# A change to a kernel

A Trainium2 kernel in raw Bass for eight cores. Each change is traced through the code before it is run; then its result is given, and at the end why.

## The inputs

From the reference program:

~~~python
kernel_name = 'mk_sandwich_d1_jaxref_1024_3f47c7'
~~~

The reference program's inputs, by name, type and shape, before any split over the cores:

~~~text
L0_attn_x: float32 [16, 2048, 1024]
L0_attn_Wq: float32 [1024, 1024]
L0_attn_Wk: float32 [1024, 1024]
L0_attn_Wv: float32 [1024, 1024]
L0_attn_Wo: float32 [1024, 1024]
L0_attn_W_gamma: float32 [16]
L0_attn_b_gamma: float32 [16]
L0_attn_W_lambda: float32 [16]
L0_attn_b_lambda: float32 [16]
L0_ffn_ln1_w: float32 [1024]
L0_ffn_ln1_b: float32 [1024]
L0_ffn_w1: float32 [4096, 1024]
L0_ffn_b1: float32 [4096]
L0_ffn_ln2_w: float32 [4096]
L0_ffn_ln2_b: float32 [4096]
L0_ffn_w2: float32 [1024, 4096]
L0_ffn_b2: float32 [1024]
~~~

## The kernel

This version passes the check below. Parts that the changes do not touch are left out, as marked.

~~~python
import numpy as np
import ml_dtypes
import concourse.bass as bass
import concourse.mybir as mybir
from concourse.bass_utils import run_bass_kernel_spmd
from contextlib import ExitStack
F32 = mybir.dt.float32
BF16 = mybir.dt.bfloat16
I16 = mybir.dt.int16
F16 = mybir.dt.float16
F8 = mybir.dt.float8e4
AF = mybir.ActivationFunctionType
ALU = mybir.AluOpType
AX = mybir.AxisListType
D = 1024
H = 16
DK = 64
HID = 4096
CH = 128
MAGIC = 1536.0
BIGM = 12582912.0
PAIR = 2
PT = PAIR * CH
class Lane:
    def __init__(self, eng):
        self.eng = eng
        self.sent = {}
        self.tail = None
    def done(self, inst, sem):
        inst.then_inc(sem, 1)
        self.sent[sem.name] = self.sent.get(sem.name, 0) + 1
        self.tail = (sem, self.sent[sem.name])
    def settle(self):
        if self.tail is not None:
            self.eng.wait_ge(self.tail[0], self.tail[1])
def build_program(n_seq, n_chunks):
    T = n_chunks * CH
    NTOK = n_seq * T
    NTT = n_seq * n_chunks
    NP = NTT // PAIR
    nc = bass.Bass("TRN2", target_bir_lowering=False)
    xd = nc.dram_tensor("x", [NTOK, D], F32, kind="ExternalInput").ap()
    wT_d = [nc.dram_tensor(nm, [D, D], F32, kind="ExternalInput").ap()
            for nm in ("wkT", "wqT", "wvT", "woT")]
    w1T_d = nc.dram_tensor("w1T", [D, HID], F32, kind="ExternalInput").ap()
    w2T_d = nc.dram_tensor("w2T", [HID, D], F32, kind="ExternalInput").ap()
    gl_d = nc.dram_tensor("gl", [4, H], F32, kind="ExternalInput").ap()
    ln_d = nc.dram_tensor("lnp", [4, HID], F32, kind="ExternalInput").ap()
    b1_d = nc.dram_tensor("b1", [1, HID], F32, kind="ExternalInput").ap()
    b2_d = nc.dram_tensor("b2", [1, D], F32, kind="ExternalInput").ap()
    identb_d = nc.dram_tensor("identb", [128, 128], BF16, kind="ExternalInput").ap()
    tri_d = nc.dram_tensor("tri", [128, 128], F32, kind="ExternalInput").ap()
    yd = nc.dram_tensor("y", [NTOK, D], F32, kind="ExternalOutput").ap()
    qw1_s = nc.dram_tensor("qw1s", [D, HID], F8, kind="Internal").ap()
    qw2_s = nc.dram_tensor("qw2s", [HID, D], F8, kind="Internal").ap()
    x2_d = nc.dram_tensor("x2s", [NTOK, D], F32, kind="Internal").ap()
    lt_d = nc.dram_tensor("lts", [NP, 32 * CH], F32, kind="Internal").ap()
    pt_d = nc.dram_tensor("pts", [NP, 2, 2, 8, CH], F32, kind="Internal").ap()
    es = ExitStack()
    def sb(name, shape, dt, stack=es):
        return stack.enter_context(nc.sbuf_tensor("s_" + name, shape, dt))
    def pt(stack, name, shape, dt=F32):
        return stack.enter_context(nc.psum_tensor(name, shape, dt))
    def sem(name):
        return es.enter_context(nc.semaphore("m_" + name))
# ... lines 66 to 73 left out
    QB = [pt(p1, "QBa", [128, 512]), pt(p1, "QBb", [128, 512])]
    AY = pt(p1, "AY", [128, 1024])
    KO = pt(p1, "KO", [128, 1024])
    TB = pt(p1, "TB", [128, 1024], BF16)
    DS = pt(p1, "DS", [128, 512])
    def sb1(name, shape, dt):
        return sb(name, shape, dt, p1)
    wsb = [sb1(n, [128, 8 * D], BF16) for n in ("wk", "wq", "wv", "wo")]
    wk_sb, wq_sb, wv_sb, wo_sb = wsb
    xnT = [sb1("xnT%d" % i, [128, 8 * PT], BF16) for i in range(3)]
    wst = [sb1("wst%d" % i, [128, 1024], F32) for i in range(6)]
    xin = [sb1("xin0", [128, D], F32), sb1("xin1", [128, D], F32)]
    ksq = sb1("ksq", [128, D], F32)
    wqo = [sb1("wqo%d" % i, [128, 1024], F8) for i in range(4)]
    Ktok = [sb1("Ktok%d" % i, [128, PAIR * D], BF16) for i in range(3)]
    Eb = [sb1("E%d" % i, [128, H * CH], F32) for i in range(3)]
    QV = [sb1("QV%d" % i, [128, 8 * 2 * PT], BF16) for i in range(2)]
    tri = sb1("tri", [128, 128], F32)
    w2x = sb1("w2x", [128, 64], F32)
    b2g = sb1("b2g", [128, 64], F32)
    glb = sb1("glb", [128, 4 * H], F32)
    xres = [sb1("xres0", [128, D], F32), sb1("xres1", [128, D], F32)]
    xn = [sb1("xn0", [128, D], BF16), sb1("xn1", [128, D], BF16)]
    Pb = [sb1("Pb%d" % i, [128, 8 * CH], F32) for i in range(2)]
    Qp = sb1("Qp", [128, 8 * CH], BF16)
    Ab = sb1("Ab", [128, H * CH], BF16)
    Vw = sb1("Vw", [128, D], BF16)
    Yfm = sb1("Yfm", [128, D], BF16)
    Sf = sb1("Sf", [128, 512], F32)
    Sbf = sb1("Sbf", [128, D], BF16)
    absacc = sb1("absacc", [128, 64], F32)
    wsum = sb1("wsum", [128, 2], F32)
    ltp = sb1("ltp", [32, 2 * CH], F32)
    ssq = sb1("ssq", [128, 64], F32)
    ksm = sb1("ksm", [128, 64], F32)
    lns = sb1("lns", [128, 32], F32)
    rnk = sb1("rnk", [128, 32], F32)
    kbar = sb1("kbar", [128, 32], F32)
    zg = sb1("zg", [128, 64], F32)
    lz = sb1("lz", [128, 64], F32)
    lr = sb1("lr", [128, 32], F32)
    rho = sb1("rho", [128, 32], F32)
    omr = sb1("omr", [128, 32], F32)
# ... lines 117 to 129 left out
    TP = [pt(p2, "TPa", [128, 1024], F16), pt(p2, "TPb", [128, 1024], F16)]
    def sb2(name, shape, dt):
        return sb(name, shape, dt, p2)
    w1r = sb2("w1r", [128, 8 * HID], F8)
    w2r = sb2("w2r", [128, 32 * D], F8)
    b1x = sb2("b1x", [128, HID], BF16)
    ln1w = sb2("ln1w", [128, D], F16)
# ... lines 137 to 152 left out
    gsq = sb2("gsq", [128, 2 * 4], F32)
    xq = sb2("xq", [128, 6 * D], F32)
    b2x = sb2("b2x", [128, D], F32)
    gel = [sb2("gel0", [128, HID], F16), sb2("gel1", [128, HID], F16)]
    qhfm = sb2("qhfm", [128, HID], BF16)
    fout = sb2("fout", [128, D], F32)
    junk = sb2("junk", [128, 1024], F16)
    p2.close()
    const_in = sem("const_in")
    glb_in = sem("glb_in")
    wst_in = [sem("wst_in%d" % i) for i in range(6)]
    fw_in = [sem("fw_in%d" % i) for i in range(6)]
    wqo_st = [sem("wqo_st%d" % i) for i in range(4)]
    x_in = [sem("x_in%d" % i) for i in range(2)]
    xres_in = [sem("xres_in%d" % i) for i in range(2)]
    x2_st = [sem("x2_st%d" % i) for i in range(2)]
    ltp_st = sem("ltp_st")
    e_in = [sem("e_in%d" % i) for i in range(3)]
    p_in = [sem("p_in%d" % i) for i in range(2)]
    rows_in = sem("rows_in")
    bias_in = sem("bias_in")
    w1_in = [sem("w1_in%d" % i) for i in range(4)]
    w2_in = [sem("w2_in%d" % i) for i in range(4)]
    xq_in = [sem("xq_in%d" % i) for i in range(6)]
    y_st = [sem("y_st%d" % i) for i in range(6)]
    vec_step = sem("vec_step")
    vec_const = sem("vec_const")
    wcast_v = sem("wcast_v")
    v_in = sem("v_in")
    nmr_in = sem("nmr_in")
    kred_done = sem("kred_done")
    gmax = sem("gmax")
    gz_ready = sem("gz_ready")
    lr_ready = sem("lr_ready")
    om_ready = sem("om_ready")
    bias_ready = sem("bias_ready")
    a_done = sem("a_done")
    t_free = sem("t_free")
    qp_ready = sem("qp_ready")
    sf_done = sem("sf_done")
    v_out = sem("v_out")
    fw_abs_v = sem("fw_abs_v")
    fw_q = sem("fw_q")
    wsum_ready = sem("wsum_ready")
    th_ready = sem("th_ready")
    act_step = sem("act_step")
    fw_abs_s = sem("fw_abs_s")
    wcast_s = sem("wcast_s")
    cen_ready = sem("cen_ready")
    xn_ready = sem("xn_ready")
    ksq_done = sem("ksq_done")
    k_out = sem("k_out")
    qv_out = sem("qv_out")
    yfm_out = sem("yfm_out")
    exp_done = sem("exp_done")
# ... lines 208 to 246 left out
    def fw_src(n):
        if n < 32:
            return w1T_d[(n // 4) * 128:(n // 4 + 1) * 128, (n % 4) * 1024:(n % 4 + 1) * 1024]
        return w2T_d[(n - 32) * 128:(n - 31) * 128, :]
    def fw_dst(n):
        if n < 32:
            return qw1_s[(n // 4) * 128:(n // 4 + 1) * 128, (n % 4) * 1024:(n % 4 + 1) * 1024]
        return qw2_s[(n - 32) * 128:(n - 31) * 128, :]
    sum_at = {c: list(range(5 * (c - 1), min(64, 5 * c))) for c in range(1, 14)}
    Q0, Q1 = 14, 29
    round_mid, round_end, clip_mid, clip_end = {}, {}, {}, {}
    for c in range(Q0, Q1 + 1):
        n = 4 * (c - Q0)
        round_mid[c] = list(range(max(0, n - 1), n + 2))
        round_end[c] = [n + 2] if c < Q1 else [n + 2, n + 3]
        clip_mid[c] = list(range(max(0, n - 2), n))
        clip_end[c] = [n, n + 1] if c < Q1 else list(range(n, n + 4))
    def summed_by_vector(n):
        return n % 4 == 0
    def carried(c):
        return c - c // n_chunks
    def xt_at(c):
        return c + 1 if c < 6 else 2 * c - 4
    def vw_at(c):
        return 7 + c + min(c, NTT - 6)
    stage = wst + [Eb[2]]
    def stage_tile(n):
        return stage[n % 6][:, 0:1024]
    def quad(ap, half, par):
        return ap[:, half * 1024:(half + 1) * 1024].rearrange(
            "p (j two t) -> p j two t", two=2, t=CH)[:, :, par, :]
    def row4(ap):
        return ap.rearrange("p (j t) -> p j t", t=CH)
    def sync_program():
        q = nc.sync
        q.dma_start(identb[:], identb_d).then_inc(const_in, 16)
        q.dma_start(tri[:], tri_d).then_inc(const_in, 16)
        q.dma_start(glb[:], gl_d.rearrange("a b -> (a b)").rearrange("(o n) -> o n", o=1)
                    .broadcast_to([128, 64])).then_inc(glb_in, 16)
        def load_x(c):
            if c >= 2:
                q.wait_ge(xn_ready, c - 1)
            q.dma_start(xin[c % 2][:], xd[c * CH:(c + 1) * CH, :]).then_inc(x_in[c % 2], 16)
        def load_w(lo, hi):
            for n in range(lo, hi):
                if n >= 6:
                    if n - 6 >= 24:
                        q.wait_ge(wcast_s, 12 + n - 6 - 23)
                    elif n % 2 == 0:
                        q.wait_ge(wcast_v, (n - 6) // 2 + 1)
                    else:
                        q.wait_ge(wcast_s, (n - 6) // 2 + 1)
                q.dma_start(stage_tile(n), wT_d[n // 8][(n % 8) * 128:(n % 8 + 1) * 128, :]
                            ).then_inc(wst_in[n % 6], 16)
        def store_gates(p):
            q.wait_ge(ltp_ready, p + 1)
            q.dma_start(lt_d[p].rearrange("(r t) -> r t", t=CH), ltp[:, 0:CH]).then_inc(ltp_st, 16)
            for i in range(2):
                q.dma_start(pt_d[p, i].rearrange("hp a t -> a hp t"),
                            ltp[i * 16:(i + 1) * 16, CH:2 * CH]).then_inc(ltp_st, 16)
            q.wait_ge(ltp_st, 48 * (p + 1))
        def spread_e(c):
            p, i = c // 2, c % 2
            if c >= 3:
                q.wait_ge(a_done, 4 * (c - 2))
                q.wait_ge(t_free, vw_at(c - 3))
            q.dma_start(Eb[c % 3][:], lt_d[p:p + 1, i * 16 * CH:(i + 1) * 16 * CH]
                        .broadcast_to([128, 16 * CH])).then_inc(e_in[c % 3], 16)
        def spread_p(c):
            p, i = c // 2, c % 2
            if c >= 2:
                q.wait_ge(qp_ready, carried(c - 2))
                q.wait_ge(sm_done, carried(c - 2))
            for hp in range(2):
                rows = pt_d[p, i, hp].rearrange("a t -> (a t)").rearrange("(o n) -> o n", o=1)
                q.dma_start(Pb[c % 2][hp * 64:(hp + 1) * 64, :],
                            rows.broadcast_to([64, 8 * CH])).then_inc(p_in[c % 2], 16)
        def load_fw(k):
            q.dma_start(wst[k % 6][:], fw_src(k % 64)).then_inc(fw_in[k % 6], 16)
        def next_tile(n):
            if summed_by_vector(n):
                q.wait_ge(fw_abs_v, n // 4 + 1)
            else:
                q.wait_ge(fw_abs_s, n - n // 4)
            load_fw(n + 6)
        def put_tile(n):
            q.wait_ge(fw_q, n + 1)
            q.dma_start(fw_dst(n), wqo[n % 4][:]).then_inc(wqo_st[n % 4], 16)
            if n + 6 < 64:
                load_fw(64 + n + 6)
        load_x(0)
        load_x(1)
        load_w(0, 6)
        load_x(2)
        load_w(6, 8)
        load_x(3)
        load_w(8, 16)
        load_x(4)
        load_w(16, 24)
        load_x(5)
# ... lines 347 to 355 left out
        def load_w2(j):
            q.dma_start(w2r[:, j * 8 * D:(j + 1) * 8 * D].rearrange("p (k n) -> p k n", k=8),
                        qw2_s[j * 1024:(j + 1) * 1024, :].rearrange("(k p) n -> p k n", p=128)
                        ).then_inc(w2_in[j], 16)
        def load_xq(c):
            q.dma_start(xq[:, (c % 6) * D:(c % 6 + 1) * D], x2_d[c * CH:(c + 1) * CH, :]
                        ).then_inc(xq_in[c % 6], 16)
        for c in range(NTT + 1):
            for n in sum_at.get(c - 1, []):
                next_tile(n)
            if 1 <= c and c + 8 < NTT:
                load_x(c + 8)
            if c < NTT:
                if c >= 2:
                    q.wait_ge(x2_st[c % 2], 16 * (c // 2))
                q.dma_start(xres[c % 2][:], xd[c * CH:(c + 1) * CH, :]).then_inc(xres_in[c % 2], 16)
            if c % 2 == 0 and c // 2 + 1 < NP:
                store_gates(c // 2 + 1)
            if c == 0:
                q.wait_ge(wcast_v, 12)
                q.wait_ge(wcast_s, 20)
            if c + 2 < NTT:
                spread_e(c + 2)
# ... lines 379 to 381 left out
            if c >= 1:
                q.wait_ge(x2_ready, c)
                q.dma_start(x2_d[(c - 1) * CH:c * CH, :], xres[(c - 1) % 2][:]
                            ).then_inc(x2_st[(c - 1) % 2], 16)
            for n in clip_end.get(c - 1, []):
                put_tile(n)
            if c + 2 < NTT:
                spread_p(c + 2)
            for n in clip_mid.get(c, []):
                put_tile(n)
            if c == NTT - 2:
                q.wait_ge(k_full, NTT)
                q.wait_ge(qv_full, 8 * NP)
                q.wait_ge(kred_done, NTT)
                for i in range(4):
                    q.wait_ge(wqo_st[i], 16 * 16)
                q.wait_ge(xn_ready, NTT)
                load_xq(0)
                for j in range(4):
                    q.dma_start(
                        w1r[:].rearrange("p (k n) -> p k n", k=8)[:, :, j * 1024:(j + 1) * 1024],
                        qw1_s.rearrange("(k p) n -> p k n", p=128)[:, :, j * 1024:(j + 1) * 1024]
                    ).then_inc(w1_in[j], 16)
                load_xq(1)
                load_w2(0)
                load_w2(1)
                load_xq(2)
        q.wait_ge(o_full, NTT)
# ... lines 410 to 423 left out
        for i in range(6):
            q.wait_ge(y_st[i], 16 * len(range(i, NTT, 6)))
    def gpsimd_program():
        q = nc.gpsimd
        L = Lane(q)
        def step(inst):
            L.done(inst, pool_step)
        def pow_in(c):
            q.wait_ge(v_in, c + 1)
            L.done(q.tensor_tensor(smi[c % 2][:, 1:2], smi[c % 2][:, 0:1], mhalf[:], ALU.pow), r_in)
        def mask(c):
            q.wait_ge(e_in[c % 3], 16 * (c // 3 + 1))
            L.done(q.affine_select(Eb[c % 3][:], Eb[c % 3][:], [[0, H], [1, CH]], ALU.is_ge, -1e30,
                                   base=0, channel_multiplier=-1), mask_done)
# ... lines 438 to 442 left out
        for c in range(NTT + 1):
            if c == NTT - 1:
                q.wait_ge(k_full, NTT)
                q.wait_ge(qv_full, 8 * NP)
                q.wait_ge(fw_q, 64)
                for (dst, row, width) in ((ln1w, 0, D), (ln1b, 1, D), (ln2w, 2, HID), (ln2b, 3, HID)):
                    q.dma_start(dst[:], ln_d[row:row + 1, 0:width].broadcast_to([128, width])
# ... lines 450 to 454 left out
            if c >= 1:
                q.wait_ge(v_out, c)
                L.done(q.tensor_tensor(smo[:, 1:2], smo[:, 0:1], mhalf[:], ALU.pow), r_out)
            if c % 2 and c + 1 < NTT:
                mask(c + 1)
            if c + 7 < NTT:
                pow_in(c + 7)
            if c % 2 and c + 2 < NTT:
                mask(c + 2)
        for c in range(NTT + 2):
# ... lines 465 to 473 left out
        for i in range(6):
            q.wait_ge(y_st[i], 16 * len(range(i, NTT, 6)))
    def tensor_program():
        e = nc.tensor
        tb = 0
        qn = 0
        def in_transposes(c):
            e.wait_ge(xn_ready, c + 1)
            if tb:
                e.wait_ge(t_free, tb)
            for kc in range(8):
                i = e.transpose(TB[:, kc * 128:(kc + 1) * 128], xn[c % 2][:, kc * 128:(kc + 1) * 128],
                                identb[:])
            i.then_inc(xT, 1)
        def k_proj(c):
            e.wait_ge(t_free, xt_at(c))
            if c:
                e.wait_ge(kred_done, min(c, 4))
            if c >= 5:
                e.wait_ge(x2_ready, c - 4)
            if c == 0:
                e.wait_ge(wcast_v, 4)
                e.wait_ge(wcast_s, 4)
            src = xnT[(c // 2) % 3]
            for eh in range(2):
                for kc in range(8):
                    lo = kc * PT + (c % 2) * 128
                    i = e.matmul(KO[:, eh * 512:(eh + 1) * 512], src[:, lo:lo + 128],
                                 wk_sb[:, kc * D + eh * 512:kc * D + (eh + 1) * 512],
                                 start=(kc == 0), stop=(kc == 7))
            i.then_inc(k_full, 1)
        def qv_proj(p, pc):
            if qn >= 2:
                e.wait_ge(qv_out, qn - 1)
            e.wait_ge(t_free, xt_at(2 * p + 1))
            if p == 0 and pc == 0:
                e.wait_ge(wcast_v, 12)
                e.wait_ge(wcast_s, 12)
            for qv in range(2):
                w = (wq_sb, wv_sb)[qv]
                for kc in range(8):
                    i = e.matmul(QB[qn % 2][:, qv * PT:(qv + 1) * PT],
                                 w[:, kc * D + pc * 128:kc * D + (pc + 1) * 128],
                                 xnT[p % 3][:, kc * PT:(kc + 1) * PT],
                                 start=(kc == 0), stop=(kc == 7))
            i.then_inc(qv_full, 1)
        def gates(p):
            e.wait_ge(lr_ready, p + 1)
            if p >= 2:
                e.wait_ge(sf_done, 2 * (p - 1))
            if p == 8:
                e.wait_ge(th_ready, 1)
            e.matmul(DS[:, 0:32], tri[:], lr[:], start=True, stop=True)
            e.matmul(DS[0:32, 64:64 + CH], lr[:], tri[:], start=True, stop=True).then_inc(gl_full, 1)
        def scores(c, half):
            base = (c % 2) * CH
            qv = QV[(c // 2) % 2]
            if half == 0:
                if c:
                    e.wait_ge(yfm_out, c)
                e.wait_ge(qv_out, 8 * (c // 2 + 1))
            else:
                e.wait_ge(a_done, 4 * c + 2)
            for j in range(4):
                for par in range(2):
                    pc = half * 4 + j
                    rows = slice(par * 64, (par + 1) * 64)
                    lo = pc * 2 * PT + base
                    i = e.matmul(AY[:, par * 512 + j * 128:par * 512 + (j + 1) * 128],
                                 qv[rows, lo + PT:lo + PT + CH], qv[rows, lo:lo + CH],
                                 start=True, stop=True)
            i.then_inc(s_full, 1)
        def v_transposes(c):
            qv = QV[(c // 2) % 2]
            e.wait_ge(qv_out, 8 * (c // 2 + 1))
            e.wait_ge(t_free, tb)
            for pc in range(8):
                lo = pc * 2 * PT + PT + (c % 2) * CH
                i = e.transpose(TB[:, pc * 128:(pc + 1) * 128], qv[:, lo:lo + CH], identb[:])
            i.then_inc(vt_full, 1)
        def state_update(c):
            kt = Ktok[(c // 2) % 3]
            e.wait_ge(t_free, vw_at(c))
            if c:
                e.wait_ge(sf_done, c)
            e.wait_ge(bias_ready, min(NP, c // 2 + 2))
            for h in range(H):
                hp, pc = h % 2, h // 2
                lo = (c % 2) * D + h * 64
                i = e.matmul(DS[hp * 64:(hp + 1) * 64, pc * 64:(pc + 1) * 64],
                             Vw[:, h * 64:(h + 1) * 64], kt[:, lo:lo + 64], start=True, stop=True)
            i.then_inc(ds_full, 1)
        def y_out_(c):
# ... lines 567 to 572 left out
            if not first:
                for pc in range(8):
                    e.matmul(AY[:, pc * 128:(pc + 1) * 128], Sbf[:, pc * 128:(pc + 1) * 128],
                             Qp[:, pc * 128:(pc + 1) * 128], start=(pc % 4 == 0), stop=False)
            for pc in range(8):
                for hp in range(2):
                    h = 2 * pc + hp
                    lo = (c % 2) * D + h * 64
                    i = e.matmul(AY[hp * 64:(hp + 1) * 64, pc * 128:(pc + 1) * 128],
                                 kt[:, lo:lo + 64], Ab[:, h * 128:(h + 1) * 128],
                                 start=first, stop=first or pc % 4 == 3)
            i.then_inc(y_full, 1)
        def o_proj(c):
            e.wait_ge(yfm_out, c + 1)
            if c == 0:
                e.wait_ge(wcast_s, 20)
            e.wait_ge(kred_done, min(NTT, c + 5))
            if c >= NTT - 4:
                e.wait_ge(x2_ready, c)
            for eh in range(2):
                for kc in range(8):
                    i = e.matmul(KO[:, eh * 512:(eh + 1) * 512], Yfm[:, kc * 128:(kc + 1) * 128],
                                 wo_sb[:, kc * D + eh * 512:kc * D + (eh + 1) * 512],
                                 start=(kc == 0), stop=(kc == 7))
            i.then_inc(o_full, 1)
        e.wait_ge(const_in, 2 * 16)
        for c in range(5):
            in_transposes(c)
            tb += 1
        k_proj(0)
        k_proj(1)
        in_transposes(5)
        tb += 1
        k_proj(2)
        gates(0)
        k_proj(3)
        for pc in range(8):
            qv_proj(0, pc)
            qn += 1
        for c in range(NTT):
            p, i = c // 2, c % 2
            v_transposes(c)
            tb += 1
            scores(c, 0)
            if p + 1 < NP:
                qv_proj(p + 1, 4 * i)
                qn += 1
            if i == 0 and p + 1 < NP:
                gates(p + 1)
            if p + 1 < NP:
                qv_proj(p + 1, 4 * i + 1)
                qn += 1
            scores(c, 1)
            if c + 4 < NTT:
                k_proj(c + 4)
            if c + 6 < NTT:
                in_transposes(c + 6)
                tb += 1
            state_update(c)
            y_out_(c)
            if p + 1 < NP:
                for k in range(2, 4):
                    qv_proj(p + 1, 4 * i + k)
                    qn += 1
            o_proj(c)
            if c == 13:
                e.wait_ge(wsum_ready, 1)
                e.wait_ge(sf_done, c + 1)
                e.matmul(DS[:, 0:2], ones[:], wsum[:], start=True, stop=True).then_inc(ws_full, 1)
        fills = 0
        def transposes(src, n0):
            if fills >= 2:
                e.wait_ge(t_out, fills - 1)
            for i8 in range(8):
                i = e.transpose(TP[fills % 2][:, i8 * 128:(i8 + 1) * 128],
                                src[:, n0 + i8 * 128:n0 + (i8 + 1) * 128], identh[:])
            i.then_inc(t_full, 1)
        e.wait_ge(qx_ready, 1)
        transposes(h1[0], 0)
        fills += 1
        def ffn1(c, j):
# ... lines 654 to 660 left out
            for half in range(2):
                for kc in range(8):
                    lo = kc * HID + j * 1024 + half * 512
                    i = e.matmul(F1[n % 2][:, half * 512:(half + 1) * 512],
                                 qxfm[c % 2][:, kc * 128:(kc + 1) * 128],
                                 w1r[:, lo:lo + 512], start=(kc == 0), stop=False)
                lo = j * 1024 + half * 512
                i = e.matmul(F1[n % 2][:, half * 512:(half + 1) * 512], dsc[c % 2][:],
# ... lines 669 to 704 left out
    def vector_program():
        e = nc.vector
        L = Lane(e)
        def step(inst):
            L.done(inst, vec_step)
        def moments(src, bns, mv):
            L.settle()
            step(e.bn_stats(bns[:, 0:6], src[:, 0:512]))
            step(e.bn_stats(bns[:, 6:12], src[:, 512:1024]))
            L.settle()
            step(e.bn_aggr(mv[:], bns[:]))
            L.settle()
        def ln_in_a(c):
            e.wait_ge(x_in[c % 2], 16 * (c // 2 + 1))
            if c >= 2:
                e.wait_ge(xn_ready, c - 1)
            moments(xin[c % 2], bns_i, mvi[c % 2])
            L.done(e.tensor_scalar(smi[c % 2][:, 0:1], mvi[c % 2][:, 1:2], 1e-5, None, ALU.add), v_in)
        def ln_in_b(c):
            e.wait_ge(r_in, c + 1)
            L.done(e.scalar_tensor_tensor(smi[c % 2][:, 2:3], mvi[c % 2][:, 0:1], -1.0,
                                          smi[c % 2][:, 1:2], ALU.mult, ALU.mult), nmr_in)
        def ln_out_a(c):
            e.wait_ge(o_full, c + 1)
            moments(KO, bns_o, mvo)
            L.done(e.tensor_scalar(smo[:, 0:1], mvo[:, 1:2], 1e-5, None, ALU.add), v_out)
        def ln_out_b(c):
            e.wait_ge(r_out, c + 1)
            e.wait_ge(xres_in[c % 2], 16 * (c // 2 + 1))
            L.done(e.scalar_tensor_tensor(xres[c % 2][:], KO[:], smo[:, 1:2], xres[c % 2][:],
                                          ALU.mult, ALU.add), x2_ready)
        def unload_xT(c):
            e.wait_ge(xT, c + 1)
            L.done(e.tensor_copy(
                xnT[(c // 2) % 3][:].rearrange("p (k t) -> p k t", k=8)
                [:, :, (c % 2) * 128:(c % 2 + 1) * 128],
                TB[:].rearrange("p (k t) -> p k t", k=8)), t_free)
        def cast_w(n):
            e.wait_ge(wst_in[n % 6], 16 * (n // 6 + 1))
            L.done(e.tensor_copy(wsb[n // 8][:, (n % 8) * D:(n % 8 + 1) * D], stage_tile(n)), wcast_v)
        def centre_w(n):
            col = absacc[:, n - 24:n - 23]
            e.wait_ge(wst_in[n % 6], 16 * (n // 6 + 1))
            step(e.tensor_reduce(col, stage_tile(n), AX.X, ALU.add))
            L.settle()
            L.done(e.tensor_scalar(col, col, -1.0 / D, None, ALU.mult), cen_ready)
        def k_reduce(c):
            lo = ((c // 2) % 2) * 32 + (c % 2) * 16
            e.wait_ge(k_out, c + 1)
            step(e.tensor_reduce(ssq[:, lo:lo + 16], ksq[:].rearrange("p (h j) -> p h j", j=DK),
                                 AX.X, ALU.add))
            L.done(e.tensor_reduce(ksm[:, lo:lo + 16], KO[:].rearrange("p (h j) -> p h j", j=DK),
                                   AX.X, ALU.add), kred_done)
        def gate_max(p):
            lo = (p % 2) * 32
            L.settle()
            L.done(e.tensor_scalar(ssq[:, lo:lo + 32], ssq[:, lo:lo + 32], 1e-24, None, ALU.max),
                   gmax)
        def gate_z(p):
            lo = (p % 2) * 32
            e.wait_ge(rn_ready, p + 1)
            step(e.scalar_tensor_tensor(kbar[:], ksm[:, lo:lo + 32], 1.0 / DK, rnk[:],
                                        ALU.mult, ALU.mult))
            L.settle()
# ... lines 769 to 772 left out
            L.settle()
            step(e.tensor_tensor(zg[:], zg[:], b2g[:], ALU.add))
            L.settle()
            L.done(e.tensor_scalar(zg[:], zg[:], 69.0, None, ALU.min), gz_ready)
        def gate_lr(p):
            e.wait_ge(glz_ready, p + 1)
            if p:
                e.wait_ge(gl_full, p)
                e.wait_ge(rho_ready, p)
            L.done(e.scalar_tensor_tensor(lr[:], lz[:, 0:32], -1.0, lz[:, 32:64],
                                          ALU.mult, ALU.subtract), lr_ready)
        def gate_om(p):
            e.wait_ge(rho_ready, p + 1)
            L.done(e.tensor_scalar(omr[:], rho[:], 1.0, -1e-30, ALU.subtract, ALU.min), om_ready)
        def gate_bias(p):
            e.wait_ge(lom_ready, p + 1)
            step(e.scalar_tensor_tensor(lom[:], lns[:], -0.5, lom[:], ALU.mult, ALU.add))
            e.wait_ge(ltp_ready, p + 1)
            if p >= 2:
                e.wait_ge(exp_done, 2 * (p - 1))
            L.settle()
            L.done(e.tensor_tensor(ebias[p % 2][:], lom[:], DS[:, 0:32], ALU.subtract), bias_ready)
        def decay_scores(c, half):
            e.wait_ge(s_full, 2 * c + half + 1)
            e.wait_ge(exp_done, c + 1)
            if c:
                e.wait_ge(y_full, c)
            for par in range(2):
                L.done(e.tensor_tensor(quad(Ab[:], half, par), row4(AY[:, par * 512:(par + 1) * 512]),
                                       quad(Eb[c % 3][:], half, par), ALU.mult), a_done)
        def weigh_v(c):
            e.wait_ge(vt_full, c + 1)
            if c:
                e.wait_ge(ds_full, c)
            L.done(e.tensor_tensor(
                Vw[:].rearrange("p (h j) -> p h j", j=DK), TB[:].rearrange("p (h j) -> p h j", j=DK),
                row4(Eb[c % 3][:])[:, :, CH - 1:CH].broadcast_to([128, H, DK]), ALU.mult), t_free)
        def scale_q(c):
            if c % n_chunks == 0:
                return
            e.wait_ge(p_in[c % 2], 32 * (c // 2 + 1))
            e.wait_ge(y_full, c)
            qq = QV[(c // 2) % 2][:].rearrange("p (a two t) -> p a two t", two=2, t=PT)[
                :, :, 0, (c % 2) * CH:(c % 2 + 1) * CH]
            L.done(e.tensor_tensor(row4(Qp[:]), qq, row4(Pb[c % 2][:]), ALU.mult), qp_ready)
        def shrink_state(c):
            if c % n_chunks == 0:
                return
            e.wait_ge(p_in[c % 2], 32 * (c // 2 + 1))
            e.wait_ge(sbf_done, c)
            L.settle()
            L.done(e.tensor_tensor(
                Sf[:].rearrange("p (a j) -> p a j", j=DK), Sf[:].rearrange("p (a j) -> p a j", j=DK),
                row4(Pb[c % 2][:])[:, :, CH - 1:CH].broadcast_to([128, 8, DK]), ALU.mult), sm_done)
        def add_state(c):
            e.wait_ge(ds_full, c + 1)
            if c % n_chunks == 0:
                if c:
                    e.wait_ge(sbf_done, c)
                L.done(e.tensor_copy(Sf[:], DS[:]), sf_done)
            else:
                L.settle()
                L.done(e.tensor_tensor(Sf[:], Sf[:], DS[:], ALU.add), sf_done)
        def sum_tile(n):
            e.wait_ge(fw_in[n % 6], 16 * (n // 6 + 1))
            L.done(e.tensor_reduce(absacc[:, n:n + 1], wst[n % 6][:], AX.X, ALU.add,
                                   apply_absolute_value=True), fw_abs_v)
        def quant_tile(n):
            k = 64 + n
            e.wait_ge(wr_ready, n + 1)
            L.settle()
            step(e.tensor_scalar(wst[k % 6][:], wst[k % 6][:], -BIGM, 1.0, ALU.add, ALU.min))
            if n >= 4:
                e.wait_ge(wqo_st[n % 4], 16 * (n // 4))
            L.settle()
            L.done(e.tensor_scalar(wqo[n % 4][:], wst[k % 6][:], -1.0, None, ALU.max, saturate=False), fw_q)
        def scale_of(src, s0, out, iw):
            step(e.tensor_reduce(s0[:, 0:1], src[:], AX.X, ALU.max, apply_absolute_value=True))
            L.settle()
            step(e.tensor_scalar(s0[:, 0:1], s0[:, 0:1], 1e-5, 1.0 / 127.0, ALU.max, ALU.mult))
            L.settle()
            step(e.reciprocal(s0[:, 1:2], s0[:, 0:1]))
            step(e.tensor_tensor(out, s0[:, 0:1], iswcol[:, iw:iw + 1], ALU.mult))
            L.settle()
        def norm_in_a(c):
            e.wait_ge(xq_in[c % 6], 16 * (c // 6 + 1))
            moments(xq[:, (c % 6) * D:(c % 6 + 1) * D], bns, mv1)
            L.done(e.tensor_scalar(sm1[:, 0:1], mv1[:, 1:2], 1.0 + 1e-5, 1e-10, ALU.mult, ALU.add),
                   v1_ready)
        def norm_in_b(c):
# ... lines 863 to 869 left out
            step(e.tensor_scalar(h[:], xq[:, (c % 6) * D:(c % 6 + 1) * D], sm1[:, 1:2],
                                 sm1[:, 2:3], ALU.mult, ALU.add))
            L.settle()
            step(e.tensor_tensor(h[:], h[:], ln1w[:], ALU.mult))
            L.settle()
            step(e.tensor_tensor(h[:], h[:], ln1b[:], ALU.add))
            L.settle()
            if c >= 2:
# ... lines 878 to 881 left out
            L.settle()
            step(e.tensor_scalar(dsc[c % 2][:], identb[:], sm1[:, 6:7], None, ALU.mult))
            L.done(e.tensor_scalar(h[:], h[:], sm1[:, 5:6], MAGIC, ALU.mult, ALU.add), qx_ready)
        def norm_hidden(c):
            g = gel[c % 2]
# ... lines 887 to 908 left out
            for half in range(2):
                L.done(e.tensor_scalar(g[:, half * 2048:(half + 1) * 2048],
                                       g[:, half * 2048:(half + 1) * 2048],
                                       sm2[:, 7:8], MAGIC, ALU.mult, ALU.add), qh_ready)
        def norm_out_a(c):
            e.wait_ge(f2_blk, 4 * (c + 1))
            L.settle()
            L.done(e.scalar_tensor_tensor(fout[:], F2[:], c2col[:, c % 2:c % 2 + 1], b2x[:],
                                          ALU.mult, ALU.add), f2_free)
            moments(fout, bns, mv3)
            L.done(e.tensor_scalar(sm3[:, 0:1], mv3[:, 1:2], 1e-5, None, ALU.add), v3_ready)
        def norm_out_b(c):
            xs = xq[:, (c % 6) * D:(c % 6 + 1) * D]
            e.wait_ge(r3_ready, c + 1)
            step(e.scalar_tensor_tensor(sm3[:, 2:3], mv3[:, 0:1], -1.0, sm3[:, 1:2],
                                        ALU.mult, ALU.mult))
            L.settle()
            step(e.tensor_scalar(fout[:], fout[:], sm3[:, 1:2], sm3[:, 2:3], ALU.mult, ALU.add))
            L.settle()
            L.done(e.tensor_tensor(xs, xs, fout[:], ALU.add), y_ready)
        step(e.memset(ones[:], 1.0))
        step(e.memset(mhalf[:], -0.5))
# ... lines 931 to 934 left out
        for cc in range(2):
            lo = cc * 16
            step(e.tensor_scalar(w2x[:, lo:lo + 16], glb[:, 0:16], -1.0, None, ALU.mult))
            step(e.tensor_scalar(b2g[:, lo:lo + 16], glb[:, 16:32], -1.0, None, ALU.mult))
            step(e.tensor_copy(w2x[:, 32 + lo:48 + lo], glb[:, 32:48]))
            step(e.tensor_copy(b2g[:, 32 + lo:48 + lo], glb[:, 48:64]))
        casts = {1: (0, 4), 2: (4, 8), 3: (8, 16), 4: (16, 24)}
        for c in range(5):
            ln_in_a(c)
            ln_in_b(c)
            unload_xT(c)
            for n in range(*casts.get(c, (0, 0)), 2):
                cast_w(n)
        k_reduce(0)
        k_reduce(1)
        ln_in_a(5)
        ln_in_b(5)
        gate_max(0)
        gate_z(0)
        gate_lr(0)
        gate_om(0)
        unload_xT(5)
        k_reduce(2)
        gate_bias(0)
        k_reduce(3)
        ln_in_a(6)
        ln_in_b(6)
        gate_max(1)
        gate_z(1)
        gate_lr(1)
        for c in range(NTT + 1):
            p, i = c // 2, c % 2
            gating = c < NTT and i == 0 and p + 1 < NP
            if c == NTT:
                e.wait_ge(rows_in, 5 * 16)
                e.wait_ge(xn_ready, NTT)
                for i in range(4):
                    e.wait_ge(wqo_st[i], 16 * 16)
                L.settle()
                step(e.tensor_copy(identh[:], identb[:]))
                norm_in_a(0)
                norm_in_b(0)
            nextgate = i == 1 and c + 4 < NTT
            if gating:
                gate_om(p + 1)
            if c >= 1:
                ln_out_a(c - 1)
            if c < NTT:
                decay_scores(c, 0)
            if c >= 1:
                ln_out_b(c - 1)
            if c < NTT:
                weigh_v(c)
                decay_scores(c, 1)
            if gating:
                gate_bias(p + 1)
            if c < NTT:
                scale_q(c)
                shrink_state(c)
            for n in clip_mid.get(c, []):
                quant_tile(n)
            if c == 0:
                for n in range(24, 32):
                    centre_w(n)
            if c + 6 < NTT:
                unload_xT(c + 6)
            if c < NTT:
                add_state(c)
            if c + 4 < NTT:
                k_reduce(c + 4)
                if i == 1:
                    gate_max(p + 2)
            if c + 7 < NTT:
                ln_in_a(c + 7)
            if nextgate:
                gate_z(p + 2)
            if c + 7 < NTT:
                ln_in_b(c + 7)
            if nextgate:
                gate_lr(p + 2)
            for n in clip_end.get(c, []):
                quant_tile(n)
            for n in sum_at.get(c, []):
                if summed_by_vector(n):
                    sum_tile(n)
            if c == 13:
                e.wait_ge(fw_abs_s, 48)
                L.settle()
                step(e.tensor_reduce(wsum[:, 0:1], absacc[:, 0:32], AX.X, ALU.add))
                L.done(e.tensor_reduce(wsum[:, 1:2], absacc[:, 32:64], AX.X, ALU.add), wsum_ready)
                e.wait_ge(ws_full, 1)
                step(e.tensor_scalar(iswcol[:], DS[:, 0:2], 1.0 / (D * HID), 1e-5, ALU.mult, ALU.max))
                L.settle()
                L.done(e.reciprocal(swcol[:], iswcol[:]), th_ready)
# ... lines 1029 to 1040 left out
    def scalar_program():
        e = nc.scalar
        L = Lane(e)
        def step(inst):
            L.done(inst, act_step)
        def ln_in_c(c):
            e.wait_ge(nmr_in, c + 1)
            if c >= 2:
                e.wait_ge(xT, c - 1)
            k = smi[c % 2]
            L.done(e.activation(xn[c % 2][:], xin[c % 2][:], AF.Identity, bias=k[:, 2:3],
                                scale=k[:, 1:2]), xn_ready)
        def cast_w(n):
            e.wait_ge(wst_in[n % 6], 16 * (n // 6 + 1))
            L.done(e.copy(wsb[n // 8][:, (n % 8) * D:(n % 8 + 1) * D], stage_tile(n)), wcast_s)
        def cast_centred(n):
            e.wait_ge(cen_ready, n - 23)
            L.done(e.activation(wsb[3][:, (n % 8) * D:(n % 8 + 1) * D], stage_tile(n), AF.Identity,
                                bias=absacc[:, n - 24:n - 23]), wcast_s)
        def unload_k(c):
            e.wait_ge(k_full, c + 1)
            if c:
                e.wait_ge(kred_done, c)
            if c >= 6:
                e.wait_ge(y_full, c - 4 - c % 2)
                e.wait_ge(ds_full, c - 4 - c % 2)
            L.done(e.activation(ksq[:], KO[:], AF.Square), ksq_done)
            L.done(e.copy(Ktok[(c // 2) % 3][:, (c % 2) * D:(c % 2 + 1) * D], KO[:]), k_out)
        def unload_qv(p, pc):
            n = 8 * p + pc
            e.wait_ge(qv_full, n + 1)
            if p >= 2:
                e.wait_ge(ds_full, 2 * (p - 1))
                e.wait_ge(qp_ready, carried(2 * p - 3))
            L.done(e.copy(QV[p % 2][:, pc * 2 * PT:(pc + 1) * 2 * PT], QB[n % 2][:]), qv_out)
        def sum_tile(n):
            e.wait_ge(fw_in[n % 6], 16 * (n // 6 + 1))
            w = wst[n % 6][:]
            L.done(e.activation(w, w, AF.Abs, accum_out=absacc[:, n:n + 1]), fw_abs_s)
        def round_tile(n):
            k = 64 + n
            e.wait_ge(fw_in[k % 6], 16 * (k // 6 + 1))
            w = wst[k % 6][:]
            L.done(e.activation(w, w, AF.Identity, bias=bigm[:],
                                scale=swcol[:, n // 32:n // 32 + 1]), wr_ready)
        def gate_norm(p):
            lo = (p % 2) * 32
            e.wait_ge(gmax, p + 1)
            if p:
                e.wait_ge(bias_ready, p)
            step(e.activation(lns[:], ssq[:, lo:lo + 32], AF.Ln))
            L.settle()
            L.done(e.activation(rnk[:], lns[:], AF.Exp, scale=-0.5), rn_ready)
        def gate_log(p):
            e.wait_ge(gz_ready, p + 1)
            step(e.activation(lz[:], zg[:], AF.Exp))
            L.settle()
            L.done(e.activation(lz[:], lz[:], AF.Ln, bias=ones[:, 0:1]), glz_ready)
        def gate_rho(p):
            e.wait_ge(lr_ready, p + 1)
            L.done(e.activation(rho[:], lr[:], AF.Exp), rho_ready)
        def gate_end(p):
            e.wait_ge(om_ready, p + 1)
            L.done(e.activation(lom[:], omr[:], AF.Ln, scale=-1.0), lom_ready)
            e.wait_ge(gl_full, p + 1)
            if p:
                e.wait_ge(ltp_st, 48 * p)
            step(e.copy(ltp[:, 0:CH], DS[0:32, 64:64 + CH]))
            L.done(e.activation(ltp[:, CH:2 * CH], DS[0:32, 64:64 + CH], AF.Exp), ltp_ready)
        def decay(c, half):
            p, i = c // 2, c % 2
            if half == 0:
                e.wait_ge(mask_done, c + 1)
                e.wait_ge(bias_ready, p + 1)
            for h in range(8 * half, 8 * half + 8):
                blk = Eb[c % 3][:, h * CH:(h + 1) * CH]
                k = e.activation(blk, blk, AF.Exp, bias=ebias[p % 2][:, i * 16 + h:i * 16 + h + 1])
            if half == 0:
                step(k)
            else:
                L.done(k, exp_done)
        def cast_state(c):
            e.wait_ge(sf_done, c + 1)
            for hp in range(2):
                i = e.copy(Sbf[hp * 64:(hp + 1) * 64, :].rearrange(
                    "p (a two j) -> p a two j", two=2, j=DK)[:, :, hp, :],
                    Sf[hp * 64:(hp + 1) * 64, :].rearrange("p (a j) -> p a j", j=DK))
                if hp == 0:
                    step(i)
                else:
                    L.done(i, sbf_done)
        def unload_y(c):
            e.wait_ge(y_full, c + 1)
            if c:
                e.wait_ge(o_full, c)
            L.done(e.copy(Yfm[:], AY[:]), yfm_out)
# ... lines 1137 to 1151 left out
        for pc in range(4):
# ... lines 1153 to 1156 left out
        for pc in range(4, 8):
# ... lines 1158 to 1210 left out
        def unload_t(dst, fill):
            e.wait_ge(t_full, fill)
            L.done(e.activation(dst, TP[(fill - 1) % 2][:], AF.Identity, bias=mmagic[:]), t_out)
# ... lines 1214 to 1226 left out
        def unload_h(d, b):
            if d > 0:
                e.wait_ge(f2_blk, 4 * (d - 1) + b + 1)
            unload_t(qhfm[:, b * 1024:(b + 1) * 1024], qh_fill[4 * d + b])
# ... lines 1231 to 1305 left out
~~~

## The check

Each version is built for the chip and then run in the instruction-level simulator with its race detector on. The run must end, and the outputs must be finite and agree with the reference within bounds. A version can fail by a data race, a semaphore race, a deadlock, NaN or inf, wrong values, a read of memory that it has not written, or a refusal by the build. The simulator fills memory that was never written with NaN and refuses most reads of bytes that still belong to an earlier tile. The race detector takes semaphore waits and drains, with what follows from them, as order. Queue order serves between TensorE's matmuls and transposes, except in the row-tile case below; on another engine it does not order a compute instruction's write after an earlier compute instruction's read, whatever the distance. It also counts as data races, when nothing orders them, two engines on one PSUM bank and 32-partition quadrant, reads included; two matmuls from different row tiles of one tiling mode into one bank and quadrant; and two Pool instructions in which different Q7 cores both read or both write the same 16 partitions, the cores being counted from each operand's start partition. A wait on an engine's compute instruction covers its earlier compute instructions. Most reads of SBUF or PSUM bytes last written under another tensor's name are refused, padding included.

## Change 1, to the kernel above

~~~diff
--- before.py
+++ after.py
@@ -84,7 +84,7 @@
     wst = [sb1("wst%d" % i, [128, 1024], F32) for i in range(6)]
     xin = [sb1("xin0", [128, D], F32), sb1("xin1", [128, D], F32)]
     ksq = sb1("ksq", [128, D], F32)
-    wqo = [sb1("wqo%d" % i, [128, 1024], F8) for i in range(4)]
+    wqo = [sb1("wqo%d" % i, [128, 1024], F8) for i in range(3)]
     Ktok = [sb1("Ktok%d" % i, [128, PAIR * D], BF16) for i in range(3)]
     Eb = [sb1("E%d" % i, [128, H * CH], F32) for i in range(3)]
     QV = [sb1("QV%d" % i, [128, 8 * 2 * PT], BF16) for i in range(2)]
@@ -101,6 +101,8 @@
     Yfm = sb1("Yfm", [128, D], BF16)
     Sf = sb1("Sf", [128, 512], F32)
     Sbf = sb1("Sbf", [128, D], BF16)
+    wks = sb1("wks", [128, 8 * 2 * H], BF16)
+    wkf = sb1("wkf", [128, 8 * H], F32)
     absacc = sb1("absacc", [128, 64], F32)
     wsum = sb1("wsum", [128, 2], F32)
     ltp = sb1("ltp", [32, 2 * CH], F32)
@@ -162,7 +164,7 @@
     glb_in = sem("glb_in")
     wst_in = [sem("wst_in%d" % i) for i in range(6)]
     fw_in = [sem("fw_in%d" % i) for i in range(6)]
-    wqo_st = [sem("wqo_st%d" % i) for i in range(4)]
+    wqo_st = [sem("wqo_st%d" % i) for i in range(3)]
     x_in = [sem("x_in%d" % i) for i in range(2)]
     xres_in = [sem("xres_in%d" % i) for i in range(2)]
     x2_st = [sem("x2_st%d" % i) for i in range(2)]
@@ -181,6 +183,9 @@
     v_in = sem("v_in")
     nmr_in = sem("nmr_in")
     kred_done = sem("kred_done")
+    wks_ready = sem("wks_ready")
+    ks_full = sem("ks_full")
+    ks_out = sem("ks_out")
     gmax = sem("gmax")
     gz_ready = sem("gz_ready")
     lr_ready = sem("lr_ready")
@@ -270,6 +275,8 @@
     def vw_at(c):
         return 7 + c + min(c, NTT - 6)
     stage = wst + [Eb[2]]
+    def k_sum_bank(c):
+        return 0
     def stage_tile(n):
         return stage[n % 6][:, 0:1024]
     def quad(ap, half, par):
@@ -331,7 +338,7 @@
             load_fw(n + 6)
         def put_tile(n):
             q.wait_ge(fw_q, n + 1)
-            q.dma_start(fw_dst(n), wqo[n % 4][:]).then_inc(wqo_st[n % 4], 16)
+            q.dma_start(fw_dst(n), wqo[n % 3][:]).then_inc(wqo_st[n % 3], 16)
             if n + 6 < 64:
                 load_fw(64 + n + 6)
         load_x(0)
@@ -393,8 +400,8 @@
                 q.wait_ge(k_full, NTT)
                 q.wait_ge(qv_full, 8 * NP)
                 q.wait_ge(kred_done, NTT)
-                for i in range(4):
-                    q.wait_ge(wqo_st[i], 16 * 16)
+                for i in range(3):
+                    q.wait_ge(wqo_st[i], 16 * len(range(i, 64, 3)))
                 q.wait_ge(xn_ready, NTT)
                 load_xq(0)
                 for j in range(4):
@@ -488,7 +495,7 @@
         def k_proj(c):
             e.wait_ge(t_free, xt_at(c))
             if c:
-                e.wait_ge(kred_done, min(c, 4))
+                e.wait_ge(k_out, min(c, 4))
             if c >= 5:
                 e.wait_ge(x2_ready, c - 4)
             if c == 0:
@@ -502,11 +509,27 @@
                                  wk_sb[:, kc * D + eh * 512:kc * D + (eh + 1) * 512],
                                  start=(kc == 0), stop=(kc == 7))
             i.then_inc(k_full, 1)
+        def k_sums(c):
+            if qn >= 2:
+                e.wait_ge(qv_out, qn - 1)
+            if c == 0:
+                e.wait_ge(wks_ready, 1)
+            elif c < 4:
+                e.wait_ge(ks_out, c)
+            src = xnT[(c // 2) % 3]
+            for kc in range(8):
+                lo = kc * PT + (c % 2) * 128
+                i = e.matmul(QB[qn % 2][:, 0:2 * H], src[:, lo:lo + 128],
+                             wks[:, kc * 2 * H:(kc + 1) * 2 * H], start=(kc == 0), stop=(kc == 7))
+            i.then_inc(ks_full, 1)
         def qv_proj(p, pc):
             if qn >= 2:
                 e.wait_ge(qv_out, qn - 1)
             e.wait_ge(t_free, xt_at(2 * p + 1))
+            if p and pc % 4 == 2:
+                e.wait_ge(ks_out, min(NTT, 2 * (p - 1) + pc // 4 + 5))
             if p == 0 and pc == 0:
+                e.wait_ge(ks_out, 4)
                 e.wait_ge(wcast_v, 12)
                 e.wait_ge(wcast_s, 12)
             for qv in range(2):
@@ -586,7 +609,7 @@
             e.wait_ge(yfm_out, c + 1)
             if c == 0:
                 e.wait_ge(wcast_s, 20)
-            e.wait_ge(kred_done, min(NTT, c + 5))
+            e.wait_ge(k_out, min(NTT, c + 5))
             if c >= NTT - 4:
                 e.wait_ge(x2_ready, c)
             for eh in range(2):
@@ -600,12 +623,16 @@
             in_transposes(c)
             tb += 1
         k_proj(0)
+        k_sums(0)
         k_proj(1)
+        k_sums(1)
         in_transposes(5)
         tb += 1
         k_proj(2)
+        k_sums(2)
         gates(0)
         k_proj(3)
+        k_sums(3)
         for pc in range(8):
             qv_proj(0, pc)
             qn += 1
@@ -625,6 +652,7 @@
             scores(c, 1)
             if c + 4 < NTT:
                 k_proj(c + 4)
+                k_sums(c + 4)
             if c + 6 < NTT:
                 in_transposes(c + 6)
                 tb += 1
@@ -748,12 +776,31 @@
             step(e.tensor_reduce(col, stage_tile(n), AX.X, ALU.add))
             L.settle()
             L.done(e.tensor_scalar(col, col, -1.0 / D, None, ALU.mult), cen_ready)
+        def head_sums():
+            e.wait_ge(wcast_v, 4)
+            e.wait_ge(wcast_s, 4)
+            L.settle()
+            for kh in range(2):
+                step(e.tensor_reduce(wkf[:, kh * 64:(kh + 1) * 64],
+                                     wk_sb[:, kh * 4 * D:(kh + 1) * 4 * D].rearrange("p (h j) -> p h j", j=DK),
+                                     AX.X, ALU.add))
+            parts = wks[:].rearrange("p (k two h) -> p k two h", k=8, two=2)
+            sums = wkf[:].rearrange("p (k h) -> p k h", k=8)
+            L.settle()
+            step(e.tensor_copy(parts[:, :, 0, :], sums))
+            L.settle()
+            L.done(e.tensor_tensor(parts[:, :, 1, :], sums, parts[:, :, 0, :], ALU.subtract), wks_ready)
+        def k_means(c):
+            bank = QB[k_sum_bank(c)]
+            lo = ((c // 2) % 2) * 32 + (c % 2) * 16
+            e.wait_ge(ks_full, c + 1)
+            step(e.tensor_copy(ksm[:, lo:lo + 16], bank[:, 0:H]))
+            L.settle()
+            L.done(e.tensor_tensor(ksm[:, lo:lo + 16], ksm[:, lo:lo + 16], bank[:, H:2 * H], ALU.add), ks_out)
         def k_reduce(c):
             lo = ((c // 2) % 2) * 32 + (c % 2) * 16
-            e.wait_ge(k_out, c + 1)
-            step(e.tensor_reduce(ssq[:, lo:lo + 16], ksq[:].rearrange("p (h j) -> p h j", j=DK),
-                                 AX.X, ALU.add))
-            L.done(e.tensor_reduce(ksm[:, lo:lo + 16], KO[:].rearrange("p (h j) -> p h j", j=DK),
+            e.wait_ge(ksq_done, c + 1)
+            L.done(e.tensor_reduce(ssq[:, lo:lo + 16], ksq[:].rearrange("p (h j) -> p h j", j=DK),
                                    AX.X, ALU.add), kred_done)
         def gate_max(p):
             lo = (p % 2) * 32
@@ -842,10 +889,10 @@
             e.wait_ge(wr_ready, n + 1)
             L.settle()
             step(e.tensor_scalar(wst[k % 6][:], wst[k % 6][:], -BIGM, 1.0, ALU.add, ALU.min))
-            if n >= 4:
-                e.wait_ge(wqo_st[n % 4], 16 * (n // 4))
-            L.settle()
-            L.done(e.tensor_scalar(wqo[n % 4][:], wst[k % 6][:], -1.0, None, ALU.max, saturate=False), fw_q)
+            if n >= 3:
+                e.wait_ge(wqo_st[n % 3], 16 * (n // 3))
+            L.settle()
+            L.done(e.tensor_scalar(wqo[n % 3][:], wst[k % 6][:], -1.0, None, ALU.max, saturate=False), fw_q)
         def scale_of(src, s0, out, iw):
             step(e.tensor_reduce(s0[:, 0:1], src[:], AX.X, ALU.max, apply_absolute_value=True))
             L.settle()
@@ -945,7 +992,11 @@
             unload_xT(c)
             for n in range(*casts.get(c, (0, 0)), 2):
                 cast_w(n)
+            if c == 2:
+                head_sums()
+        k_means(0)
         k_reduce(0)
+        k_means(1)
         k_reduce(1)
         ln_in_a(5)
         ln_in_b(5)
@@ -954,8 +1005,10 @@
         gate_lr(0)
         gate_om(0)
         unload_xT(5)
+        k_means(2)
         k_reduce(2)
         gate_bias(0)
+        k_means(3)
         k_reduce(3)
         ln_in_a(6)
         ln_in_b(6)
@@ -968,8 +1021,8 @@
             if c == NTT:
                 e.wait_ge(rows_in, 5 * 16)
                 e.wait_ge(xn_ready, NTT)
-                for i in range(4):
-                    e.wait_ge(wqo_st[i], 16 * 16)
+                for i in range(3):
+                    e.wait_ge(wqo_st[i], 16 * len(range(i, 64, 3)))
                 L.settle()
                 step(e.tensor_copy(identh[:], identb[:]))
                 norm_in_a(0)
@@ -996,6 +1049,8 @@
             if c == 0:
                 for n in range(24, 32):
                     centre_w(n)
+            if c + 4 < NTT:
+                k_means(c + 4)
             if c + 6 < NTT:
                 unload_xT(c + 6)
             if c < NTT:
~~~

### Trace

1. The hunks, in order.
 - `wqo` and `wqo_st` go from 4 slots to 3. `put_tile` and `quant_tile` index by `n % 3`, and the two drain waits loop over `range(3)`.
 - New SBUF `wks` (512 B per partition) and `wkf` (512 B). New semaphores `wks_ready`, `ks_full`, `ks_out`. `k_sum_bank` returns 0.
 - `k_proj` and `o_proj` wait on `k_out` where they waited on `kred_done`.
 - `k_sums` on TensorE writes `QB[qn % 2][:, 0:32]`. `qv_proj` gains waits on `ks_out`.
 - `head_sums` builds `wks`. `k_means` reads `QB[0]` into `ksm`. `k_reduce` keeps only the `ksq` part and waits on `ksq_done`.
 - Calls are added in the prologues and loops of TensorE and VectorE.

2. Space: `wqo` loses 1024 B and the two new tensors add 1024 B, so the net is zero. Tensors between them move down by 1024 B, and the later tensors of the second stage are partly unprinted, so the new overlaps there cannot be formed.

3. Does `k_sums` write the bank that `k_means` reads? In the prologue `qn = 0`, so bank 0. After `qv_proj(0, 0..7)`, `qn = 8`. In trip c two calls come before `k_sums(c + 4)`, so `qn = 8 + 4c + 2`: 10 at c=0, 66 at c=14, always even. `QB[k_sum_bank(c)]` is that bank.

4. Order on `QB[0]`. The bank's last use was n = qn-2, and `e.wait_ge(qv_out, qn - 1)` covers its unload. The next writer is `qv_proj(p+1, 4i+2)`, which waits for `ks_out >= min(NTT, 2p + i + 5)`, that is c+5, and `k_means(c + 4)` is the (c+5)th increment. In the prologue `ks_out >= c` separates the sums, and `e.wait_ge(ks_out, 4)` guards `qv_proj(0, 0)`. The bank is ordered both ways.

5. Are the operands right? `wk_sb` halves of 4096 columns reduce to 64 sums each, index kc*16+h; `parts` places 16 high and 16 low bf16 columns per kc, matching `wks[:, kc*32:(kc+1)*32]`. The low half is the rounding remainder, so high plus low keeps about 16 bits. In `k_means` the add has one PSUM input and one SBUF input; the Trainium skill's PSUM page allows at most one tensor input from PSUM. `head_sums` settles between dependent steps, and it waits for `wcast_v` 4 and `wcast_s` 4, which cover tiles 0 to 7. The scalar prologue is unprinted, so whether casts 5 and 7 come before `ln_in_c(3)` there cannot be read.

6. Is `KO` still protected without `kred_done`? `k_reduce` no longer reads `KO`. The reader left is `unload_k`, whose second instruction increments `k_out`, and `x2_ready` covers the layer norm. `k_proj(5)` needs `x2_ready >= 1`, which implies `o_proj(0)`, which waited for `k_out >= 5`. `ksq` is overwritten only after `kred_done >= c`, and read only after `ksq_done >= c + 1`. Ordered.

7. `ksm`: `k_means` comes before `k_reduce` of the same c on VectorE; the settle in `gate_max` waits for `kred_done`, covering it, and `gate_z` follows. The slot of pair p-2 was read long before, with many settles between. Closed by those waits.

8. The three `wqo` slots. `quant_tile(n)` waits for `wqo_st[n % 3] >= 16 * (n // 3)`, the store of tile n-3. Is that store always issued by Sync without needing later VectorE work? For c = 14 + k, VectorE quantizes 4k-2 and 4k-1 (`clip_mid`), then 4k and 4k+1 (`clip_end`). In trip c Sync puts `clip_end.get(c - 1)` = 4k-4, 4k-3 after `q.wait_ge(x2_ready, c)`, and then `clip_mid.get(c)` = 4k-2, 4k-1 after `spread_p(c + 2)`.

9. Middle trip, c=20, k=6. VectorE tile 22 needs the store of 19, put in Sync trip 19. Tile 23 needs 20, put in Sync trip 20 after `x2_ready >= 20`; `ln_out_b(19)` gave that earlier in VectorE trip 20. Tile 24 needs 21, the same place. Tile 25 needs 22, put after `spread_p(22)`, whose `qp_ready` and `sm_done` at `carried(20)` come from `scale_q(20)` and `shrink_state(20)`, ahead of the quantizing. So ordinary trips run, only with less slack than four slots gave.

10. Last trip, c=29. Here `clip_end[c]` is `list(range(n, n + 4))` with n=60, so VectorE does 58, 59 and then 60, 61, 62, 63, all in trip 29.
 - Tile 60 needs the store of 57, put in Sync trip 29 (`clip_end[28]` = 56, 57).
 - Tile 61 needs 58 and tile 62 needs 59, both in `clip_mid[29]`, Sync trip 29.
 - Tile 63 waits `wqo_st[0] >= 16 * 21 = 336`. Slot 0 holds tiles 0, 3, ..., 60; there are 21 of them, so 336 includes the store of tile 60.

11. Where is tile 60 put? It is in `clip_end[29]`, which Sync handles with `clip_end.get(c - 1, [])` in trip c=30. Before that, in the same trip, Sync runs `q.wait_ge(x2_ready, c)` with c=30.

12. Who raises `x2_ready` to 30? Only `ln_out_b` does, once per call; `ln_out_b(29)` is the thirtieth, called as `ln_out_b(c - 1)` in VectorE trip c=30. VectorE is in order and is still in trip 29, held at `wqo_st[0] >= 336` inside `quant_tile(63)`. So VectorE waits for Sync's store of tile 60, and Sync waits for VectorE's next trip. `x2_ready` stands at 29 and `wqo_st[0]` at 320.

13. Could anything else break the cycle? No printed line other than `put_tile` increments `wqo_st`, and tile 60 is put once. With four slots tile 63 needed the store of 59, put in Sync trip 29, so the old code did not meet this. NTT has to exceed 30 for all 64 stores to precede the `c == NTT - 2` drain, so trips 29 and 30 both exist.

14. The drain constants: `len(range(i, 64, 3))` gives 22, 21, 21, summing to 64. They are right but not reached.

15. Weighing: the new bank sharing, the moved reads and the arithmetic close on printed waits. The cycle at tile 63 holds on every schedule, as each wait can be met only by the other engine's later work. The unseen scalar order and the shifted second-stage overlaps remain open; the first could only add another hang, and most of the second lies after trip 29. The forecast is a deadlock between VectorE and Sync.

Verdict before the run: it deadlocks (chance of passing: 3 in 100).

### Result

The version deadlocked.

~~~text
DeadlockException: Deadlock detected!
simulate(): machine quiescent with 5 timeline(s) still parked — deadlock:
  Core 0: DVE waits for SP, SP waits for DVE.
  Core 0: DVE is stuck at I-2485 (EventSemaphore, just before kernel.py:895): m_wqo_st0 (Sem114) is 320 and must be >= 336. SP I-21939 (DMACopy, kernel.py:341) would add 16, but comes 3 instructions after I-21936, where SP is stuck; 1 more instruction would add to it.
  Core 0: SP is stuck at I-21936 (EventSemaphore, just before kernel.py:391): m_x2_ready (Sem204) is 29 and must be >= 30. DVE I-2503 (TensorScalarPtr, kernel.py:762) would add 1, but comes 18 instructions after I-2485, where DVE is stuck; 2 more instructions would add to it.
  Core 0: ACT is stuck at I-6983 (EventSemaphore, just before kernel.py:1191): m_y_full (Sem196) is 30 and must be >= 31. PE I-14686 (Matmult, kernel.py:604) would add 1, but comes 54 instructions after I-14632, where PE is stuck; 1 more instruction would add to it.
  Core 0: PL is stuck at I-22350 (EventSemaphore, just before kernel.py:464): m_v_out (Sem169) is 29 and must be >= 30. DVE I-2495 (TensorScalarPtr, kernel.py:758) would add 1, but comes 10 instructions after I-2485, where DVE is stuck; 2 more instructions would add to it.
  Core 0: PE is stuck at I-14632 (EventSemaphore, just before kernel.py:565): m_a_done (Sem165) is 120 and must be >= 122. DVE I-2499 (TensorTensor, kernel.py:848) would add 1, but comes 14 instructions after I-2485, where DVE is stuck; 7 more instructions would add to it.
~~~

## Trying a fix

Steps 10 to 12 found this: DVE at `m_wqo_st0` 320 of 336 is `quant_tile(63)`, and SP at `m_x2_ready` 29 of 30 precedes the store of tile 60. Tile 63 has to be clipped after `ln_out_b(29)`, so moving it to trip 30 keeps three slots.

~~~diff
--- before.py
+++ after.py
@@ -266,5 +266,6 @@
         round_end[c] = [n + 2] if c < Q1 else [n + 2, n + 3]
         clip_mid[c] = list(range(max(0, n - 2), n))
-        clip_end[c] = [n, n + 1] if c < Q1 else list(range(n, n + 4))
+        clip_end[c] = [n, n + 1] if c < Q1 else list(range(n, n + 3))
+    clip_mid[Q1 + 1] = [63]
     def summed_by_vector(n):
         return n % 4 == 0
~~~

In trip 30 `ln_out_b(29)` precedes `quant_tile(63)`, so Sync can store tiles 60 to 62 first. Sync then puts tile 63 from `clip_mid`, before the `NTT - 2` drain, whose counts 22, 21, 21 still hold. Pool's wait for `fw_q` 64 comes at `NTT - 1`. The main new exposure is behind the old stop: the second stage's `xq` loads may now overlap `Ktok`, shifted down by 1024 bytes, and the layout is partly unprinted. That leaves moderate risk. Chance of passing: 83 in 100.

The patched version passed the check.

The pass confirms that the cycle is gone and that the later trips and the second stage run, with `xq` loads and the moved `Ktok` in place; it was not run on a chip. The patch cures the fault and keeps three slots. "Tile 63 has to be clipped after `ln_out_b(29)`" is too strong: Sync could put tile 60 in trip 29 after `clip_mid`. The patch gives up quantizing tile 63 in trip 29.

## Why change 1 failed

With three slots, `quant_tile(n)` may come only where Sync can issue the store of tile n-3 without a later VectorE step. That follows from the code's own waits. In the four-slot kernel tile 63 needed the store of 59, which `clip_mid` puts in Sync trip 29. The Trainium skill's page on debugging hangs lists unsatisfiable semaphore waits as a cause, so a chip would hang too; not run there.

The trace in hindsight. Step 7 names the wrong semaphore for pairs 0 and 1: in the prologue `ln_in_a` and `ln_in_b` come between `k_reduce` and `gate_max`, so the settle in `gate_max` waits on `nmr_in`, a later VectorE increment that covers `ksm` as well, and its conclusion stands. Steps 10 to 12 decided the case and hold. Step 9's claim that ordinary trips run is borne out, since the failing run reached trip 29.

Step 5 left open the unprinted scalar prologue; the run passed it, so no hang lies there. Step 2 left open the shifted second-stage overlaps; the failing run did not settle them, but the patched version passed with the same slots and tensors. Steps 3 to 7 closed the bank sharing and the moved waits, and the patched version bears that out. No second fault showed.

To carry over. When a ring of staging slots loses a slot, recompute for every batch, a longer last one included, which store each reuse wait needs, and check that the storing engine can issue it without a later step of the waiting engine.
